# A change to a kernel

A Trainium2 kernel in raw Bass. Each change is traced through the code before it is run; then its result is given, and at the end why.

## The inputs

From the reference program:

~~~python
kernel_name = 'mk_sandwich_d1_jaxref_r8_afa092'
_drawn_inputs = setup_inputs
def setup_inputs(seed: int=0):
    np.random.seed(seed)
    _w = jnp.asarray
    def _L0_attn_setup():
        import jax, jax.numpy as jnp
        import numpy as np
        B, S, E, H = (4, 512, 128, 16)
        D = E // H
        def _phi(x):
            return jax.nn.elu(x) + 1.0
        key = jax.random.key(seed)
        k1, k2, k3 = jax.random.split(key, 3)
        x = jax.random.normal(k1, (B, S, E), dtype=jnp.float32)
        W_qkv = jax.random.normal(k2, (E, 3 * E), dtype=jnp.float32) * E ** (-0.5)
        b_qkv = jnp.zeros((3 * E,), dtype=jnp.float32)
        W_proj = jax.random.normal(k3, (E, E), dtype=jnp.float32) * E ** (-0.5)
        b_proj = jnp.zeros((E,), dtype=jnp.float32)
        return {'x': x, 'W_qkv': W_qkv, 'b_qkv': b_qkv, 'W_proj': W_proj, 'b_proj': b_proj}
    _L0_attn_in = _L0_attn_setup()
    def _L0_ffn_setup():
        import jax, jax.numpy as jnp
        import numpy as np
        EPS = 1e-05
        LN_EPS = 1e-05
        NUM_EXPERTS = 8
        TOP_K = 2
        HIDDEN = 128
        INTER = 256
        def _swiglu(x, wg, wu, wd):
            return jax.nn.silu(x @ wg) * (x @ wu) @ wd
        key = jax.random.key(seed)
        ks = jax.random.split(key, 10)
        B, S, H, I, E = (8, 512, HIDDEN, INTER, NUM_EXPERTS)
        std_h = 1.0 / np.sqrt(H)
        std_i = 1.0 / np.sqrt(I)
        return {'x': jax.random.normal(ks[0], (B, S, H), dtype=jnp.float32), 'ln_scale': jnp.ones((H,), dtype=jnp.float32), 'ln_bias': jnp.zeros((H,), dtype=jnp.float32), 'gate_w': jax.random.normal(ks[1], (E, H), dtype=jnp.float32) * 0.01, 'Wg': jax.random.normal(ks[2], (E, H, I), dtype=jnp.float32) * std_h, 'Wu': jax.random.normal(ks[3], (E, H, I), dtype=jnp.float32) * std_h, 'Wd': jax.random.normal(ks[4], (E, I, H), dtype=jnp.float32) * std_i, 'sWg': jax.random.normal(ks[5], (H, I), dtype=jnp.float32) * std_h, 'sWu': jax.random.normal(ks[6], (H, I), dtype=jnp.float32) * std_h, 'sWd': jax.random.normal(ks[7], (I, H), dtype=jnp.float32) * std_i}
    _L0_ffn_in = _L0_ffn_setup()
    _d = {'L0_attn_x': _L0_attn_in['x'], 'L0_attn_W_qkv': _L0_attn_in['W_qkv'], 'L0_attn_b_qkv': _L0_attn_in['b_qkv'], 'L0_attn_W_proj': _L0_attn_in['W_proj'], 'L0_attn_b_proj': _L0_attn_in['b_proj'], 'L0_ffn_ln_scale': _L0_ffn_in['ln_scale'], 'L0_ffn_ln_bias': _L0_ffn_in['ln_bias'], 'L0_ffn_gate_w': _L0_ffn_in['gate_w'], 'L0_ffn_Wg': _L0_ffn_in['Wg'], 'L0_ffn_Wu': _L0_ffn_in['Wu'], 'L0_ffn_Wd': _L0_ffn_in['Wd'], 'L0_ffn_sWg': _L0_ffn_in['sWg'], 'L0_ffn_sWu': _L0_ffn_in['sWu'], 'L0_ffn_sWd': _L0_ffn_in['sWd']}
    _x0 = _d['L0_attn_x']
    _d['L0_attn_x'] = jax.random.normal(jax.random.fold_in(jax.random.key(seed), 1), (8, 1024, 128), dtype=_x0.dtype)
    del _x0
    return _d
def setup_inputs(seed=0):
    import zlib
    import numpy as np
    out = dict(_drawn_inputs(seed))
    spreads = {'L0_attn_b_qkv': (0.0, 0.1),
     'L0_attn_b_proj': (0.0, 0.1),
     'L0_ffn_ln_scale': (1.0, 0.2),
     'L0_ffn_ln_bias': (0.0, 0.1)}
    factors = {}
    for name, (base, spread) in spreads.items():
        noise = np.random.default_rng([zlib.crc32(name.encode()), seed]).standard_normal(out[name].shape)
        drawn = base * np.exp(spread * noise) if base else spread * noise
        out[name] = jnp.asarray(drawn.astype(out[name].dtype))
    for name, factor in factors.items():
        out[name] = (out[name] * factor).astype(out[name].dtype)
    return out
~~~

## The kernel

This version passes the check below. Parts that the changes do not touch are left out, as marked.

~~~python
import concourse.bass as bass
from concourse import mybir
from contextlib import ExitStack
import functools
import itertools
import math
P = 128
E = 128
B, S = 8, 1024
NT = S // P
HEADS, D = 16, 8
INTER = 256
IC = INTER // P
NE = 8
TOK = B * S
W = 2 * P
CAP = TOK + W
ROW = E + 16
QU = 8
HALF = QU // 2
YB = 4
MIX = 4
LISTS = 6
N1 = LISTS * QU
N2 = 24
TABLE = N1 + N2
UNITS = TABLE - 1
HALVES = TABLE // HALF
GROUPS = TABLE // QU
SLOTS = NE * CAP + NE * W
PADS = 2 * (NE * W + NE * W)
TILES = 2
WSLOTS = 4
RING = 4
X_AHEAD = 3
BORDER_ROWS = {N1 - 3: (), N1 - 2: (N1,), N1 - 1: (N1 + 1,), N1: (N1 + 2, N1 + 3)}
BORDER_PACK = N1 - 2
DOWN_AFTER = 2
SLOTS_C = 4
LANES = 4
SEG = 3 * NE
ORDER = ("e", "e", "e", "s", "s", "e", "e", "s", "s", "e", "e", "e")
L_ORDER = ("e", "e", "e", "e", "s", "s", "s", "s", "e", "e", "e", "e")
PER_STEP = len(ORDER)
PLAIN_STEP = B + 1
# ... lines 46 to 54 stand in the diff
L_X1_OF_SLOT = {7: range(0, 2), 8: range(2, 4), 9: range(4, 6), 10: range(6, 7), 11: range(7, 8)}
# ... lines 56 to 62 stand in the diff
WARM = 10
COLUMNS_AT = 2
FILL_FIRST = 15
FILL_LAST = 10
PHI_NEXT_AT = (20, 23)
PHI_1_AT = (5, 9, 13, 16, 20)
THIRD = 0.375
X_STATS_AT = (16, 17, 18, 19, 21, 22, 24, 25)
PHI_AT = (15, 17, 20, 23, 25, 26, 29)
WEIGHTS_AT = (17, 19, 22, 23, 24, 25, 27)
ROUTER_AT = tuple(range(43, 59))
PRODUCTS_AT = (40, 47, 58, 66)
SLOTS_AT = (59, 60, 61, 62)
TABLE_AT = tuple(range(1, 36))
RANK_AT = 4
PACK_AT = 5
HEAD = ("d", "x", "k", "k", "d", "x", "k", "k")
MIX_AHEAD = 2
SUMS_SLOT = 1
ATTN_SLOT = (2, 2, 3, 3)
U_SLOT = (2, 3)
L_U_SLOT = (4, 4)
L_LOGITS_SLOT = 4
LOGITS_SLOT = 3
RANK_SLOT = 9
XN_SLOT = 10
Q_SLOT = 11
U_OF_SLOT = 1
L_U_OF_SLOT = 4
XN_OF_SLOT = {3: range(0, 1), 4: range(1, 3), 5: range(3, 4), 6: range(4, 6), 7: range(6, 7), 8: range(7, 8)}
FIRST_XNORM = 4
STAGES = 7
ROWS_AT = (4, 5)
LAST_ROWS_AT = {2: (0, 1), 3: (2, 3), 4: (4, 5), 5: (6, 7)}
TABLE_FIRST = 14
C_LOAD_AT = (58, 59, 60, 62, 63)
# ... lines 99 to 106 stand in the diff
EXP_SLOT = {B - 1: PER_STEP - 2, B: 5}
E_WEIGHTS_AT = (81, 82, 83, 84, 85)
L_WEIGHTS_AT = (68, 69, 70, 71, 81)
Y_EVERY = 4
LAST_ROWS_FROM = PLAIN_UNIT - 1
Y_BEHIND = 3
XNT_AT = 6
Q_AT = 6
XN_TILES = {1: range(0, 4), 2: range(4, 6), 4: range(6, 8)}
EXP_AT = 5
M_SPINE = 90
M_PHI_AT = (0, 1, 5, 8, 13, 18, 25)
M_X_STATS_AT = (41, 43, 45, 47, 49, 51, 52, 54, 56)
M_WEIGHTS_AT = (2, 3, 4, 6, 7, 9)
M_TAILS_AT = (10, 11, 12, 14, 15, 16, 17, 19, 20)
M_HIDDEN_AT = (25, 33, 38, 48, 53, 58, 62, 66, 70, 76, 80, 86)
M_TABLE_AT = tuple(range(21, 63))
M_ROUTER_AT = tuple(range(54, 71))
M_SLOTS_AT = (78, 79, 81, 82, 83)
L_SPINE = 124
L_HIDDEN_AT = (8, 13, 19, 25, 59, 66, 74, 82, 92, 102, 112, 122)
L_TABLE_AT = tuple(range(33, 48)) + tuple(range(83, 118))
L_ROUTER_AT = tuple(range(50, 67))
L_SLOTS_AT = (75, 76, 77, 78, 79)
P_STRAND = 9
KEEP = 2 * NT * E + NT
def program(nc, x, w_qkv, b_qkv, w_proj, b_proj, ln_scale, ln_bias, gate_w, wg, wu, wd, swg, swu, swd, out):
    f32, f32r, bf16, i32 = mybir.dt.float32, mybir.dt.float32r, mybir.dt.bfloat16, mybir.dt.int32
    ALU, ACT, AX = mybir.AluOpType, mybir.ActivationFunctionType, mybir.AxisListType
    ds = bass.ds
    x_v = x.rearrange("b (p t) f -> b p (t f)", t=NT)
    out_v = out.rearrange("b (p t) f -> b p (t f)", t=NT)
    wgu_dram = nc.dram_tensor("wgu_dram", (NE, P, 2 * INTER), f32, kind="Internal").ap()
    slots_dram = nc.dram_tensor("slots_dram", (SLOTS, ROW), f32, kind="Internal").ap()
    routed_dram = nc.dram_tensor("routed_dram", (2 * TOK + PADS, E), f32, kind="Internal").ap()
    routed_v = routed_dram[0:2 * TOK, :].rearrange("(b p t) f -> b p (t f)", b=B, p=P)
    ctx = ExitStack()
    with ctx:
        def sb(name, shape, dt=f32):
            return ctx.enter_context(nc.sbuf_tensor(name, shape, dt))
        def pb(name):
            return ctx.enter_context(nc.psum_tensor(name, [P, 512], f32))
        def sem(name):
            return ctx.enter_context(nc.semaphore(name))
        wqkv = sb("wqkv", [P, 3 * E])
        wgu = [sb("wgu_slots", [P, NE, 2 * INTER]), sb("pair_rows", [P, NE, 2 * INTER])]
        wdn = sb("wdn", [P, NE, IC * E])
        swgu = sb("swgu", [P, 2 * INTER])
        swdn = sb("swdn", [P, IC * E])
        means = sb("means", [P, IC * (NE + 1)])
# ... lines 157 to 199 left out
        sum_a, gap_a, mean_a = (sb(f"{i}_a", [P, NT]) for i in ("sum", "gap", "mean"))
        sum_r, gap_r, mean_r, var_r = (sb(f"{i}_r", [P, 2 * NT]) for i in ("sum", "gap", "mean", "var"))
# ... lines 202 to 244 left out
        to = sb("to", [P, SEG])
# ... lines 246 to 271 left out
        sq, r_t = sb("sq", [P, B, NT]), sb("r_t", [P, B - SUMMED, NT])
        r_c = sb("r_c", [P, len(C_GROUPS), 2 * NT])
        bank_t = [pb("bank_t0"), pb("bank_t1")]
        bank_p = [pb("bank_p0"), pb("bank_p1")]
        bank_g = [pb("bank_g0"), pb("bank_g1")]
        bank_h = [pb("bank_h0"), pb("bank_h1")]
        ring = [bank_g[0], bank_h[0], bank_g[1], bank_h[1]]
        gate_banks, up_banks = [bank_g[0], bank_p[0]], [bank_h[0], bank_p[1]]
        row_banks, y_banks = [bank_g[1], bank_t[0]], [bank_h[1], bank_t[1]]
        alone_row_banks, alone_y_banks = [bank_g[1], bank_p[0]], [bank_h[1], bank_p[1]]
# ... lines 282 to 302 left out
        sq_ready, tail_ps, sq_done = sem("sq_ready"), sem("tail_ps"), sem("sq_done")
# ... lines 304 to 308 left out
        dve_passed, pool_passed = sem("dve_passed"), sem("pool_passed")
        att_sb, pq_sb, pk_sb, kvm_sb = sem("att_sb"), sem("pq_sb"), sem("pk_sb"), sem("kvm_sb")
        x1_done = sem("x1_done")
        r_ready, oh_ready, slots_ready = sem("r_ready"), sem("oh_ready"), sem("slots_ready")
        hid_sb, yi_sb = sem("hid_sb"), sem("yi_sb")
        shid_sb = sem("shid_sb")
        pads_ready, table_ready = sem("pads_ready"), sem("table_ready")
        res_ready = sem("res_ready")
        lane_out = [sem("lane_out0"), sem("lane_out1"), sem("lane_out2"), sem("lane_out3")]
        pads_in = sem("pads_in")
        xb_in = [sem(f"xb_in{i}") for i in range(QU)]
        y_out = [[sem(f"y_out{i}_{t}") for t in range(TILES)] for i in range(YB)]
        stored = sem("stored")
        minus_set = sem("minus_set")
        pair_in = [sem(f"pair_in{i}") for i in range(SLOTS_C)]
        last_in = [sem(f"last_in{i}") for i in range(QUARTERS)]
        pair_sum, pair_read = sem("pair_sum"), sem("pair_read")
        def of(b, n, k=0):
            return b * n + k
        def is_int(b):
            return isinstance(b, int)
        def w_unit(i):
            return wgu[0][:, i % WSLOTS, :]
        def pair(b):
            places = [work[:, 1 + 2 * i:3 + 2 * i, :].rearrange("p a n -> p (a n)") for i in range(2)]
            places += [pad_rows[:, :, :].rearrange("p e n -> p (e n)")[:, 0:2 * NT * E], u_rows_[:, :, :, :].rearrange("p a t n -> p (a t n)")[:, 0:2 * NT * E]]
            return places[b % SLOTS_C].rearrange("p (t c n) -> p t c n", c=2, n=E)
        def kept(b, a, z):
            return keep[:, ds(b, 1), a:z].rearrange("p b n -> p (b n)")
        def u_bank(i):
            return bank_t[1 - i]
        def gate_bank(k):
            return gate_banks[k % 2 if k >= PLAIN else 0]
        def up_bank(k):
            return up_banks[k % 2 if k >= PLAIN else 0]
        def row_bank(n):
            if n < ALONE_UNIT:
                return row_banks[0]
            return (row_banks if n >= PLAIN_UNIT else alone_row_banks)[n % 2]
        def y_bank(n):
            if n < ALONE_UNIT - DOWN_AFTER:
                return y_banks[0]
            return (y_banks if n >= PLAIN_UNIT else alone_y_banks)[n % 2]
        def sy_bank(m, half):
            return alone_y_banks[half] if m == B - 1 else y_banks[0]
        def kv_bank(f, i):
            return (bank_g[0], bank_h[0], bank_p[0], bank_p[1])[i] if f >= MIX else bank_p[i % 2]
        def down_block(i):
            if i < IC:
                return swdn[:, i * E:(i + 1) * E]
# ... lines 359 to 365 stand in the diff
        def order(j):
            return ORDER if j + MIX < B else L_ORDER
        def slot_of(n):
            if n >= PLAIN_UNIT:
                return PLAIN + n - PLAIN_UNIT
            j, i = divmod(n, QU)
            return j * PER_STEP + [at for at, what in enumerate(order(j)) if what == "e"][i]
        def slots_of(step):
            j, shared, unit = step - MIX, 0, (step - MIX) * QU
            for i, what in enumerate(order(j) if step < PLAIN_STEP else ("e",) * QU):
                k = j * PER_STEP + i
                if what == "e":
                    yield k, unit, None
                    unit += 1
                else:
                    yield k, None, (shared // 2, shared % 2)
                    shared += 1
        def rows_before(n):
            return BORDER_ROWS.get(n, range(n + X_AHEAD, min(n + X_AHEAD + 1, UNITS)))
        def own_ring(m):
            return 0 <= m < MIX - 1
        def has(b):
            return 0 <= b < B
        block = ctx.enter_context(nc.Block())
        @block.sync
        def _(sp):
            def load_x(b):
                if b >= 2:
                    sp.wait_ge(x_loaded[b % 2], 16 * (b // 2))
                sp.dma_start(kept(b, 0, NT * E), x_v[b, :, :]).then_inc(x_loaded[b % 2], 16)
            load_x(0)
            sp.dma_start(wqkv[:, :], w_qkv).then_inc(qkv_loaded, 16)
            sp.dma_start(bias_row[:, :], b_qkv.rearrange("(a n) -> a n", a=1)).then_inc(qkv_loaded, 16)
            sp.dma_start(gate_t[:, :], gate_w.rearrange("e f -> f e"), allow_slow_non_contiguous=True).then_inc(w_loaded, 16)
            sp.dma_start(ln_sc[:, :], ln_scale.rearrange("(f a) -> f a", a=1)).then_inc(w_loaded, 16)
            sp.dma_start(ln_bi[:, :], ln_bias.rearrange("(f a) -> f a", a=1)).then_inc(w_loaded, 16)
            load_x(1)
            sp.dma_start(swgu[:, 0:INTER], swg).then_inc(sw_loaded, 16)
            sp.dma_start(swgu[:, INTER:2 * INTER], swu).then_inc(sw_loaded, 16)
            sp.dma_start(swdn[:, :].rearrange("p (c n) -> p c n", c=IC), swd.rearrange("(c p) n -> p c n", p=P)).then_inc(sw_loaded, 16)
            load_x(2)
            load_x(3)
            for h in range(2):
                e = slice(h * NE // 2, (h + 1) * NE // 2)
                stage = gu_stage[:, h, :].rearrange("p (e n) -> p e n", e=NE // 2)
                sp.dma_start(stage[:, :, 0:INTER], wg[e, :, :].rearrange("e p n -> p e n")).then_inc(ew_loaded, 16)
                sp.dma_start(stage[:, :, INTER:2 * INTER], wu[e, :, :].rearrange("e p n -> p e n")).then_inc(ew_loaded, 16)
            for e in range(NE):
                sp.dma_start(wdn[:, e, :].rearrange("p (c n) -> p c n", c=IC), wd[e, :, :].rearrange("(c p) n -> p c n", p=P)).then_inc(ew_loaded, 16)
            sp.wait_ge(ew_loaded, 16 * (4 + NE))
# ... lines 416 to 453 left out
                sp.wait_ge(res_ready, i + 1)
                sp.dma_start(out_v[b, :, :], kept(b, 0, NT * E)).then_inc(stored, 16)
            def store_last():
                mid = NT // 2 * E
                for i, (a, z) in enumerate(((0, mid), (mid, 2 * mid))):
                    sp.wait_ge(res_ready, B + i)
                    sp.dma_start(out_v[B - 1, :, a:z], kept(B - 1, a, z)).then_inc(stored, 16)
            def rows_landed(batches):
                for lane in lane_out:
                    sp.wait_ge(lane, 16 * (2 * NT // LANES) * batches)
            def y_landed(units):
                for place in range(YB):
                    for done in y_out[place]:
                        sp.wait_ge(done, 16 * len([n for n in range(units) if n // HALF % YB == place]))
            sp.wait_ge(table_ready, 1)
            sp.wait_ge(w_out, 32)
            for n in range(WSLOTS):
                load_weights(n)
            rows_landed(2)
            for n in range(QU):
                load_unit(n)
            for n in range(UNITS - WSLOTS):
                j, i = divmod(n, QU)
                sp.wait_ge(up_ps, slot_of(n) + 1)
                if i == QU - WSLOTS and j < LISTS:
                    sp.wait_ge(table_ready, j + 2)
                load_weights(n + WSLOTS)
                if n in PADS_AT:
                    load_pads(PADS_AT[n])
                for half in range(2):
                    if j < LISTS - 1 and i == ROWS_AT[half]:
                        sp.wait_ge(table_ready, j + 2)
                        sp.wait_ge(yi_sb, 2 * j + half + 1)
                        rows_landed(min(j + 3, B))
                        for at in range(half * HALF, half * HALF + HALF):
                            load_unit((j + 1) * QU + at)
                if j == LISTS - 1 and i in LAST_ROWS_AT:
                    sp.wait_ge(table_ready, j + 2)
                    sp.wait_ge(yi_sb, 2 * j + LAST_ROWS_AT[i][0] // HALF + 1)
                    sp.wait_ge(pads_in, 16 * NE)
                    rows_landed(B)
                    for at in LAST_ROWS_AT[i]:
                        load_unit((j + 1) * QU + at)
                if N1 <= n < UNITS - QU:
                    if i % HALF == 0:
                        sp.wait_ge(yi_sb, n // HALF + 1)
                    load_unit(n + QU)
                if n == C_LOAD_AT[0]:
                    y_landed(FIRST_DONE)
# ... lines 503 to 509 stand in the diff
            for i, b in enumerate(STORES):
                store(b, i)
            store_last()
            sp.wait_ge(stored, 16 * (B + 1))
        @block.gpsimd
        def _(pool):
            g = nc.gpsimd
            n = [0]
            def link(ins):
                n[0] += 1
                ins.then_inc(setup, 1)
            link(g.memset(ident[:, :], 0.0))
            link(g.memset(ones[:, :], 1.0))
            link(g.memset(ones_bf[:, :], 1.0))
            link(g.memset(tri[:, :], 1.0))
            link(g.memset(head_mask[:, :], 1.0))
            link(g.memset(lower[:, :, :], 1.0))
            link(g.memset(took[:, 0:1], 0.0))
            link(g.memset(done[:, :], 0.0))
            link(g.memset(ends[:, 0:1], 0.0))
            link(g.memset(starts[:, :], float(NE * ((1 << SHIFT) + CAP))))
            for i in range(2):
                link(g.memset(u_row[i][:, :, E + 4:ROW], 0.0))
            link(g.memset(v1[:, :, E:E + 1], 1.0))
            link(g.memset(total[:, :], 0.0))
            link(g.memset(total_bf[:, :], 0.0))
            link(g.iota(rank_of[:, :], [[-1, NE]], base=NE, channel_multiplier=0, allow_small_or_imprecise_dtypes=True))
            for e in range(NE):
                link(g.memset(region[:, e:e + 1], float(e * CAP)))
            for e in range(NE):
                link(g.memset(expert_key[:, e:e + 1], float(e * ((1 << SHIFT) + CAP))))
            link(g.iota(first_row[:, :], [[W, N2]], base=0, channel_multiplier=0, allow_small_or_imprecise_dtypes=True))
            for i in range(QU):
                link(g.memset(powers[:, i:i + 1], float(NE ** i)))
            link(g.memset(unit_e[:, 0:2], 0.0))
            link(g.iota(tok2[:, :].rearrange("p (b t) -> p b t", b=B), [[2 * S, B], [2, NT]], base=0, channel_multiplier=2 * NT, allow_small_or_imprecise_dtypes=True))
            link(g.iota(unit_no[:, :], [[1, TABLE]], base=0, channel_multiplier=0, allow_small_or_imprecise_dtypes=True))
            pool.wait_ge(setup, n[0])
            link(g.affine_select(out=ident[:, :], in_=ident[:, :], compare_op=ALU.not_equal, fill=1.0, base=0, pattern=[[-1, P]], channel_multiplier=1))
            link(g.affine_select(out=tri[:, :], in_=tri[:, :], compare_op=ALU.is_gt, fill=0.0, base=0, pattern=[[1, P]], channel_multiplier=-1))
            link(g.affine_select(out=lower[:, :, :], in_=lower[:, :, :], compare_op=ALU.is_ge, fill=0.0, base=0, pattern=[[1, SEG], [-1, SEG]], channel_multiplier=0))
            link(g.affine_select(out=head_mask[:, :], in_=head_mask[:, :], compare_op=ALU.is_ge, fill=0.0, base=0, pattern=[[-D, HEADS]], channel_multiplier=1))
            pool.wait_ge(setup, n[0])
            g.affine_select(out=head_mask[:, :], in_=head_mask[:, :], compare_op=ALU.is_ge, fill=0.0, base=D - 1, pattern=[[D, HEADS]], channel_multiplier=-1).then_inc(consts, 1)
            pool.wait_ge(zero_rows, 2)
            link(g.iota(spare_rows[:, :, E:E + 1], [[2, TILES * NE], [0, 1]], base=2 * TOK + 2 * NE * W, channel_multiplier=2 * TILES * NE, allow_small_or_imprecise_dtypes=True))
            link(g.iota(pad_rows[:, :, E:E + 1], [[2 * P, TILES * NE], [0, 1]], base=2 * TOK, channel_multiplier=2, allow_small_or_imprecise_dtypes=True))
            pool.wait_ge(setup, n[0])
            pool.sem_inc(spares, 1)
# ... lines 559 to 590 left out
        def _(pe):
            mm = nc.tensor.matmul
            pe.wait_ge(consts, 1)
            def gate_sums():
                pe.wait_ge(setup_ps, 1)
                mm(bank_h[0][:, 0:NE], ones[:, :], gate_s[:, :], start=True, stop=True)
                mm(bank_h[0][:, NE:2 * NE], ln_bi_w[:, :], gate_t[:, :], start=True, stop=True).then_inc(setup_ps, 1)
            def attn(k, uses):
                pe.wait_ge(kvm_sb, of(k, 1, 1))
                pe.wait_ge(pq_sb, of(k, 2, 2))
                for i in uses:
# ... lines 602 to 605 left out
                    for h in range(2):
                        t = 2 * i + h
                        mm(bank_p[i % 2][:, 256 * h:256 * h + E + HEADS], pqT[:, t * P:(t + 1) * P], kvm[:, :], start=h == 0, stop=False)
                    sums = bank_p[i % 2][:, :].rearrange("p (h n) -> p h n", h=2)[:, :, E:E + HEADS]
                    mm(sums, ones_bf[:, 0:P], eps_z[:, :, :], start=False, stop=True).then_inc(attn_ps, 1)
            def transpose_xn(f, halves=range(2)):
                pe.wait_ge(xn_act, of(f, 1, 1))
                for i in halves:
# ... lines 614 to 625 left out
                    for t in range(4 * i, 4 * i + 4):
                        last = nc.tensor.transpose(bank_t[i][:, (t % 4) * P:(t % 4 + 1) * P], xn[:, t, 0:E], ident[:, :])
                    last.then_inc(xnT_ps, 1)
            def queries(f):
                for i in range(2):
# ... lines 631 to 633 left out
                    mm(bank_p[i][:, :], wqkv[:, 0:E], xnT[:, i * 512:(i + 1) * 512], start=True, stop=True).then_inc(q_ps, 1)
# ... lines 635 to 651 left out
            def sums(f):
                for t in range(NT):
                    if t % 2 == 0:
                        pe.wait_ge(pk_sb, of(f, 4, t // 2 + 1))
                    last = mm(bank_t[0][:, 0:E + 1], pk[:, t, :], v1[:, t, 0:E + 1], start=t == 0, stop=t == NT - 1)
                last.then_inc(sum_ps, 1)
            def shared(m, par, stage, tiles=range(4)):
# ... lines 659 to 661 left out
                first = m == 0 and half == 0
# ... lines 663 to 666 left out
                if first and stage == 0:
# ... lines 668 to 677 left out
                if stage in (2, 5):
                    gate_up(1, 0)
                    if not first:
                        pe.wait_ge(sy_sb, of(m, 2, half))
                    gate_up(1, 1)
                if stage in (4, 6):
                    if first:
# ... lines 685 to 699 left out
            def logits(k):
                for t in range(NT):
                    if t % 4 == 0:
                        pe.wait_ge(uT_sb, of(k, 2, t // 4 + 1))
                    last = mm(bank_t[1][:, t * NE:(t + 1) * NE], uT[:, t * P:(t + 1) * P], gate_c[:, :], start=True, stop=True)
                last.then_inc(logit_ps, 1)
            def ranks(m):
                pe.wait_ge(oh_ready, of(m, 1, 1))
                o = bank_t[1][:, 64:64 + (NT + 1) * NE]
# ... lines 709 to 714 left out
            def fill(bank, products):
                for _ in range(products):
                    mm(bank[:, 0:P], ident[:, :], ident[:, :], start=True, stop=True)
            def step(s, par):
# ... lines 719 to 721 left out
                if m == 0:
                    fill(bank_h[1], FILL_FIRST)
# ... lines 724 to 795 left out
            def mixed(s):
                m, first = s - 1, (s - MIX) * QU
# ... lines 798 to 800 left out
                kv, heads, rows = itertools.count(), itertools.count(first - DOWN_AFTER), itertools.count(first)
                if not has(s):
                    pe.wait_ge(att_sb, 4 * B)
                for what in HEAD:
                    if what == "d" and first:
                        n = next(heads)
                        down(n, e[n - first])
# ... lines 808 to 812 left out
                def down_of(i):
                    k_, n_, piece_ = slots[i]
                    if n_ is not None:
                        down(n_, e[n_ - first])
                    elif piece_[1]:
                        shared_down(k_, m, piece_[0])
                for i, (k, n, piece) in enumerate(slots):
# ... lines 820 to 841 left out
                    if piece is None:
                        if n + MIX_AHEAD < first + QU:
# ... lines 844 to 858 left out
            fill(bank_h[1], COLUMNS_AT)
            pe.wait_ge(qkv_loaded, 16 * 2)
            mm(bank_g[0][:, 0:3 * E], ones[:, :], wqkv[:, :], start=True, stop=False)
            pe.wait_ge(bias_ready, 2)
            mm(bank_g[0][:, 0:3 * E], ones[0:1, :], bias_row[:, :], start=False, stop=True).then_inc(column_ps, 1)
            fill(bank_h[1], WARM - COLUMNS_AT)
# ... lines 865 to 915 left out
            for b in range(SUMMED, B):
                sum_routed(b)
        @block.scalar
        def _(act):
            A = nc.scalar.activation
            def xnT_of(f, halves=range(2)):
                for i in halves:
                    act.wait_ge(xnT_ps, of(f, 2, i + 1))
                    A(xnT[:, i * 512:(i + 1) * 512], bank_t[i][:, :], ACT.Identity, bias=ones[:, 0:1]).then_inc(xnT_sb, 1)
            def exps_q(f):
                for i in range(2):
                    act.wait_ge(q_ps, of(f, 2, i + 1))
                    A(q_e[:, i, :], bank_p[i][:, :], ACT.Exp, bias=minus1[:, 0:1]).then_inc(q_exp, 1)
# ... lines 929 to 1041 left out
            def mixed(s):
                m, first = s - 1, (s - MIX) * QU
# ... lines 1044 to 1048 left out
                kv, heads, rows = itertools.count(), itertools.count(first - DOWN_AFTER), itertools.count(first)
                for what in HEAD:
                    if what == "d" and first:
# ... lines 1052 to 1057 left out
                def down_read(i):
                    _, n_, piece_ = slots[i]
# ... lines 1060 to 1063 left out
                for i, (k, n, piece) in enumerate(slots):
# ... lines 1065 to 1071 left out
                    if n is not None and n + MIX_AHEAD < first + QU:
# ... lines 1073 to 1089 left out
            def c_norm(b):
                g = [b >= first for first, _ in C_GROUPS].count(True) - 1
                act.wait_ge(rc_ready, g + 1)
                for t in range(NT):
                    y = kept(b, (NT + t) * E, (NT + t + 1) * E)
                    at = (b - C_GROUPS[g][0]) * NT + t
                    ins = A(y, y, ACT.Copy, scale=r_c[:, g, at:at + 1])
                ins.then_inc(y_normed, 1)
            def early_squares():
                for b in range(SUMMED):
                    if b >= 2:
                        act.wait_ge(sq_ready, b - 1)
                    place = (v1, xn)[b % 2]
                    for t in range(NT):
                        if t % 4 == 0:
                            act.wait_ge(pair_read, 2 * b + t // 4 + 1)
                        ins = A(place[:, t, 0:E], kept(b, (NT + t) * E, (NT + t + 1) * E), ACT.Square, accum_out=sq[:, b, t:t + 1])
                        if t == NT - 1:
                            ins.then_inc(sq_ready, 1)
                        yield
            def squares(b):
                i = b - SUMMED
                place = hid_s[:, i, :, :] if i < 2 else act_s[:, :, :]
                n_t = NT // len(sum_banks(b))
                for t in range(NT):
                    if t % n_t == 0:
                        act.wait_ge(tail_ps, 2 * i + t // n_t + 1)
                    ins = A(place[:, t // 4, t % 4 * E:(t % 4 + 1) * E], summed(b, t), ACT.Square, accum_out=sq[:, b, t:t + 1])
                    if t == NT - 1 or b == B - 1 and t == NT // 2 - 1:
                        ins.then_inc(sq_done, 1)
            def plain(n):
                for row in rows_before(n):
                    x_of(row)
                silu_of(slot_of(n))
                if n >= N1 or n - DOWN_AFTER >= PLAIN_UNIT:
                    y_of(n - DOWN_AFTER)
            pieces = early_squares()
            for s in range(MIX, PLAIN_STEP):
                mixed(s)
            for i in range(DOWN_AFTER):
                y_of(PLAIN_UNIT - DOWN_AFTER + i)
            for i in range(X_AHEAD):
                x_of(PLAIN_UNIT + i)
            for n in range(PLAIN_UNIT, N1):
                plain(n)
            for n in range(N1, UNITS):
                plain(n)
                for _ in range(SQUARES_AT.get(n, 0)):
                    next(pieces, None)
# ... lines 1139 to 1152 stand in the diff
            base, n = [0], [0]
            def inc(ins):
                n[0] += 1
                ins.then_inc(dve, 1)
                return n[0]
            def wait(k=None):
                dv.wait_ge(dve, base[0] + (n[0] if k is None else k))
            def link(ins):
                inc(ins)
                wait()
            def rsqrt(dst, var, t):
                k = inc(v.tensor_scalar(dst.bitcast(i32), var.bitcast(i32), -0.5, float(0x5f3759df), ALU.mult, ALU.add))
                yield
                wait(k)
                k = inc(v.tensor_tensor(t, dst, dst, ALU.mult))
                yield
                wait(k)
                k = inc(v.tensor_tensor(t, t, var, ALU.mult))
                yield
                wait(k)
                k = inc(v.scalar_tensor_tensor(out=t, in0=t, scalar=-10.0 / 3.0, in1=t, op0=ALU.add, op1=ALU.mult))
                yield
                wait(k)
                k = inc(v.scalar_tensor_tensor(out=dst, in0=t, scalar=5.0, in1=dst, op0=ALU.add, op1=ALU.mult))
                yield
                wait(k)
                k = inc(v.tensor_tensor(t, dst, dst, ALU.mult))
                yield
                wait(k)
                k = inc(v.scalar_tensor_tensor(out=t, in0=t, scalar=-0.5 * THIRD ** 3, in1=var, op0=ALU.mult, op1=ALU.mult))
                yield
                wait(k)
                k = inc(v.scalar_tensor_tensor(out=dst, in0=t, scalar=1.5 * THIRD, in1=dst, op0=ALU.add, op1=ALU.mult))
                yield
                wait(k)
            def tile_stats(src, st):
                for t in range(NT):
                    k = inc(v.bn_stats(st(t), src(t)))
                    if t < NT - 1:
                        yield
                return k
            def moments(st, mean2, sums, gap, var, eps, k):
                wait(k)
                inc(v.scalar_tensor_tensor(out=sums, in0=st[:, :, 2], scalar=eps, in1=st[:, :, 5], op0=ALU.add, op1=ALU.add))
                k = inc(v.tensor_tensor(gap, st[:, :, 1], st[:, :, 4], ALU.subtract))
                yield
                inc(v.tensor_tensor(mean2, st[:, :, 1], st[:, :, 4], ALU.add))
                wait(k)
                k = inc(v.scalar_tensor_tensor(out=gap, in0=gap, scalar=0.25, in1=gap, op0=ALU.mult, op1=ALU.mult))
# ... lines 1202 to 1218 left out
            def bias_into_weights():
                dv.wait_ge(column_ps, 1)
                v.scalar_tensor_tensor(out=wqkv[:, :], in0=bank_g[0][:, 0:3 * E], scalar=-1.0 / E, in1=wqkv[:, :], op0=ALU.mult, op1=ALU.add).then_inc(bias_in, 1)
            def weights_setup():
# ... lines 1223 to 1228 left out
                v.tensor_copy(gate_b[:, :], bank_h[0][:, NE:2 * NE])
                v.scalar_tensor_tensor(out=gate_c[:, :], in0=bank_h[0][:, 0:NE], scalar=-1.0 / E, in1=gate_s[:, :], op0=ALU.mult, op1=ALU.add).then_inc(setup_ps, 1)
                yield
            def phi(f):
                for i in range(2):
                    dv.wait_ge(q_exp, of(f, 2, i + 1))
                    v.scalar_tensor_tensor(out=pqT[:, i * 512:(i + 1) * 512], in0=q_e[:, i, :], scalar=1.0, in1=bank_p[i][:, :],
# ... lines 1236 to 1244 left out
                v.tensor_tensor(kvm[:, 0:E].rearrange("p (h m) -> p h m", m=D), bank_t[0][:, 0:E].rearrange("p (h m) -> p h m", m=D),
                                head_mask[:, :].unsqueeze(2).to_broadcast([P, HEADS, D]), ALU.mult)
                v.tensor_scalar(kvm[:, E:E + HEADS], head_mask[:, :], bank_t[0][:, E:E + 1], None, ALU.mult).then_inc(kvm_sb, 1)
# ... lines 1248 to 1262 left out
            def attention(f):
                for i in range(4):
                    dv.wait_ge(attn_ps, of(f, 4, i + 1))
                    a = bank_p[i % 2][:, :].rearrange("p (h n) -> p h n", h=2)
# ... lines 1267 to 1331 left out
            def router(m, par):
                dv.wait_ge(logit_ps, of(m, 1, 1))
                c = inc(v.tensor_tensor(lg[:, :, :], bank_t[1][:, 0:NT * NE].rearrange("p (t e) -> p t e", e=NE), bc(r_4[:, :]), ALU.mult))
# ... lines 1335 to 1396 left out
            def slots(m, par):
                dv.wait_ge(rank_ps, of(m, 1, 1))
                wait(total_at[0])
                if m == B - 2:
                    inc(v.tensor_copy(cnt6[:, :], bank_t[1][:, 128:128 + NE]))
                cnt_at[0] = inc(v.tensor_copy(cnt[:, :], bank_t[1][:, 128:128 + NE]))
                v.tensor_tensor(pos[:, :, :], bank_t[1][:, 64:128].rearrange("p (t e) -> p t e", e=NE), per_e(region[:, :]), ALU.add).then_inc(rank_read, 1)
# ... lines 1404 to 1564 left out
            def step(s, par):
# ... lines 1566 to 1573 left out
                if s == 0:
                    for _ in side[0][0]:
                        for _ in range(FIRST_XNORM):
                            next(side[1][0], None)
                for i, _ in enumerate(main(s, par)):
# ... lines 1579 to 1584 left out
                for strand, _ in side:
                    for _ in strand:
                        pass
            def hiddens(s):
                for k, _, _ in slots_of(s):
# ... lines 1590 to 1594 left out
            def mixed(s, par):
# ... lines 1596 to 1612 left out
                for strand in (spine, *(strand for strand, _ in side)):
                    assert next(strand, side) is side
            for i, _ in enumerate(x_first(0, 0)):
# ... lines 1616 to 1623 left out
            for _ in weights_setup():
                pass
            for s in range(MIX):
                for _ in step(s, s % 2):
                    pass
# ... lines 1629 to 1650 left out
            def unit(n):
                if n % HALF == 0:
                    for _ in tails(n // HALF):
                        pass
                hidden(slot_of(n))
            def c_adds(b):
                routed, shared = pair(b), kept(b, NT * E, 2 * NT * E).rearrange("p (t n) -> p t n", n=E)
                half = [slice(0, NT // 2), slice(NT // 2, NT)]
                dv.wait_ge(pair_in[b % SLOTS_C], 16 * (b // SLOTS_C + 1))
                for h in range(2):
                    v.tensor_tensor(routed[:, half[h], 0, :], routed[:, half[h], 0, :], routed[:, half[h], 1, :], ALU.add).then_inc(pair_sum, 1)
                    yield
                for h in range(2):
                    dv.wait_ge(pair_sum, 2 * b + h + 1)
                    v.tensor_tensor(shared[:, half[h], :], shared[:, half[h], :], routed[:, half[h], 0, :], ALU.add).then_inc(pair_read, 1)
                    yield
            def root(r, sums, var, t):
                wait(inc(v.tensor_scalar(var, sums, 1.0 / E, LN_EPS, ALU.mult, ALU.add)))
                yield from rsqrt(r, var, t)
            def c_scale(g):
                first, batches = C_GROUPS[g]
                n_t = batches * NT
                dv.wait_ge(sq_ready, first + batches)
                yield from root(r_c[:, g, 0:n_t], sq[:, first:first + batches, :].rearrange("p b t -> p (b t)"), ve[:, 0:n_t], nt_[:, 0:n_t])
                dv.sem_inc(rc_ready, 1)
            def c_out(b, r, y_of, tiles=range(NT)):
                dv.wait_ge(x1_shifted, b + 1)
                for t in tiles:
                    x1 = kept(b, t * E, (t + 1) * E)
                    ins = v.scalar_tensor_tensor(out=x1, in0=y_of(t), scalar=r[:, t:t + 1], in1=x1, op0=ALU.mult, op1=ALU.add)
                    if t < tiles[-1]:
                        if t % 2:
                            yield
                ins.then_inc(res_ready, 1)
                yield
            def c_add_out(b):
                dv.wait_ge(y_normed, b - FUSED + 1)
                dv.wait_ge(x1_shifted, b + 1)
                v.tensor_tensor(kept(b, 0, NT * E), kept(b, 0, NT * E), kept(b, NT * E, 2 * NT * E), ALU.add).then_inc(res_ready, 1)
                yield
            def routed_sum(b, t):
                return kept(b, (NT + t) * E, (NT + t + 1) * E)
            def weave(a, z):
                for _ in itertools.zip_longest(a, z):
                    yield
            def own_root(b, tiles):
                t = slice(tiles.start, tiles.stop)
                yield from root(r_t[:, b - SUMMED, t], sq[:, b, t], ve[:, t], nt_[:, t])
            def routed_out(b):
                g = [b >= first for first, _ in C_GROUPS].count(True) - 1
                at = (b - C_GROUPS[g][0]) * NT
                return c_out(b, r_c[:, g, at:at + NT], functools.partial(routed_sum, b))
            def summed_out(b, tiles=range(NT)):
                return c_out(b, r_t[:, b - SUMMED, :], functools.partial(summed, b), tiles)
            def last_stage():
                yield from c_adds(0)
                yield from c_adds(1)
                yield from c_adds(2)
                yield from weave(c_scale(0), itertools.chain(c_adds(3), c_adds(4)))
# ... lines 1710 to 1727 stand in the diff
                mixed(s, s % 2)
            final = last_table()
            for _ in range(TABLE_FIRST):
                next(final)
            for n_ in range(PLAIN_UNIT, N1):
                unit(n_)
                for _ in range(P_STRAND):
                    next(final, None)
            assert not any(True for _ in final)
            rest = last_stage()
            for n_ in range(N1, UNITS):
                unit(n_)
                for _ in range(C_STRANDS.get(n_, 0)):
                    held = next(rest)
                    assert not held
            for _ in rest:
                pass
_INS = ['L0_attn_x', 'L0_attn_W_qkv', 'L0_attn_b_qkv', 'L0_attn_W_proj', 'L0_attn_b_proj', 'L0_ffn_ln_scale',
        'L0_ffn_ln_bias', 'L0_ffn_gate_w', 'L0_ffn_Wg', 'L0_ffn_Wu', 'L0_ffn_Wd', 'L0_ffn_sWg', 'L0_ffn_sWu', 'L0_ffn_sWd']
def kernel(**inputs):
    import numpy as _np
    import concourse.bacc as _bacc
    from concourse import mybir as _mybir
    from concourse.bass_utils import run_bass_kernel_spmd as _run
    nc = _bacc.Bacc("TRN2", target_bir_lowering=False, num_devices=1)
    arrays, args = {}, []
    for name in _INS:
        a = _np.ascontiguousarray(inputs[name])
        arrays[f"in_{name}"] = a
        args.append(nc.dram_tensor(f"in_{name}", a.shape, _mybir.dt.from_np(a.dtype), kind="ExternalInput").ap())
    args.append(nc.dram_tensor("out_dram", (B, S, E), _mybir.dt.float32, kind="ExternalOutput").ap())
    program(nc, *args)
    r = _run(nc, [arrays], core_ids=[0])
    return r.results[0]["out_dram"]
~~~

## The check

Each version is built for the chip and then run in the instruction-level simulator with its race detector on. The run must end, and the outputs must be finite and agree with the reference within bounds. A version can fail by a data race, a semaphore race, a deadlock, NaN or inf, wrong values, a read of memory that it has not written, or a refusal by the build. The simulator fills memory that was never written with NaN and refuses most reads of bytes that still belong to an earlier tile.

## Change 1, to the kernel above

~~~diff
--- before.py
+++ after.py
@@ -46,9 +46,9 @@
 PLAIN = (PLAIN_STEP - MIX) * PER_STEP
 PLAIN_UNIT = (PLAIN_STEP - MIX) * QU
 ALONE_UNIT = (B - MIX) * QU
-C_GROUPS = ((0, 1), (1, 2), (3, 2), (5, 1))
+C_GROUPS = ((0, 1), (1, 2), (3, 2))
 FUSED = 2
-STORES = (0, 1, 2, 4, 5, 6, 3)
+STORES = (0, 1, 4, 2, 3, 5, 6)
 X1_TILES = {2: range(0, 2), 3: range(2, 5), 4: range(5, 6), 5: range(6, 8)}
 X1_OF_SLOT = {5: range(0, 2), 6: range(2, 3), 7: range(3, 4), 8: range(4, 5), 9: range(5, 6), 10: range(6, 7), 11: range(7, 8)}
 CENTRE_AT = (0, 1, 2, 3, 4, 5)
@@ -56,7 +56,7 @@
 SIGNS_AT, BIAS_AT = 8, 18
 FIRST = 5
 FIRST_DONE = N1 + NE
-SECOND_DONE = 64
+SECOND_DONE = 63
 LN_EPS = 1e-5
 EPS = 1e-5
 SHIFT = 17
@@ -99,8 +99,7 @@
 C_STRANDS = {60: 3, 61: 3, 62: 3, 63: 3, 64: 3, 65: 3, 66: 2, 67: 4, 68: 3, 69: 3, 70: 2}
 SQUARES_AT = {61: 2, 62: 4, 63: 4, 64: 4, 65: 4, 66: 4, 67: 5, 68: 5, 69: 4, 70: 4}
 QUARTERS = 4
-SUMMED = B - 2
-BY_UNITS = 5
+SUMMED = B - 3
 PADS_AT = {36: range(0, 1), 37: range(1, 2), 38: range(2, 3), 39: range(3, 4), 40: range(4, 6), 41: range(6, 8)}
 L_PADS_AT = (82, 83, 84)
 L_RANK_SLOT = 7
@@ -359,7 +358,7 @@
             return wdn[:, (i - IC) // IC, (i - IC) % IC * E:((i - IC) % IC + 1) * E]
         scaled = wgu[1][:, :, :].rearrange("p e n -> p (e n)").rearrange("p (c n) -> p c n", n=E)
         def sum_banks(b):
-            return ((bank_g[0], bank_p[0]), (bank_h[0], bank_p[1], bank_t[1], bank_h[1]))[b - SUMMED]
+            return ((bank_g[1], bank_t[0]), (bank_g[0], bank_p[0]), (bank_h[0], bank_p[1], bank_t[1], bank_h[1]))[b - SUMMED]
         def summed(b, t):
             n_t = NT // len(sum_banks(b))
             return sum_banks(b)[t // n_t][:, t % n_t * E:(t % n_t + 1) * E]
@@ -503,7 +502,7 @@
                 if n in C_LOAD_AT:
                     load_pair(C_LOAD_AT.index(n))
             y_landed(SECOND_DONE)
-            for b in range(BY_UNITS, B - 1):
+            for b in range(SUMMED, B - 1):
                 load_pair(b)
             y_landed(UNITS)
             load_last_pair()
@@ -1139,14 +1138,12 @@
             for n in range(UNITS - DOWN_AFTER, UNITS):
                 y_of(n)
             act.wait_ge(hid_sb, PLAIN + UNITS - PLAIN_UNIT)
-            for _ in range(BY_UNITS * NT - sum(SQUARES_AT.values())):
+            for _ in range(SUMMED * NT - sum(SQUARES_AT.values())):
                 next(pieces)
             c_norm(2)
-            for _ in pieces:
-                pass
-            squares(SUMMED)
             c_norm(3)
-            squares(SUMMED + 1)
+            for b in range(SUMMED, B):
+                squares(b)
         @block.vector
         def _(dv):
             v = nc.vector
@@ -1710,18 +1707,19 @@
                 yield from routed_out(0)
                 yield from c_scale(1)
                 yield True
-                yield from routed_out(1)
-                yield from weave(c_scale(2), c_adds(5))
+                yield from weave(c_scale(2), routed_out(1))
+                yield from routed_out(4)
                 yield from c_add_out(2)
-                yield from weave(c_scale(3), routed_out(4))
+                yield from c_add_out(3)
                 dv.wait_ge(sq_done, 1)
-                yield from weave(own_root(B - 2, range(NT)), routed_out(5))
-                yield from summed_out(B - 2)
-                yield from c_add_out(3)
+                yield from own_root(5, range(NT))
+                yield from summed_out(5)
+                dv.wait_ge(sq_done, 2)
+                yield from own_root(6, range(NT))
                 first, second = range(NT // 2), range(NT // 2, NT)
-                dv.wait_ge(sq_done, 2)
-                yield from own_root(B - 1, first)
                 dv.wait_ge(sq_done, 3)
+                yield from weave(own_root(B - 1, first), summed_out(6))
+                dv.wait_ge(sq_done, 4)
                 yield from weave(own_root(B - 1, second), summed_out(B - 1, first))
                 yield from summed_out(B - 1, second)
             for s in range(MIX, PLAIN_STEP):
~~~

### Trace

1. The diff, hunk by hunk.
 - `C_GROUPS` loses `(5, 1)`, so `r_c` has 3 groups instead of 4. `STORES` becomes `(0, 1, 4, 2, 3, 5, 6)`.
 - `SECOND_DONE` goes from 64 to 63, which changes the value SP waits for on the `y_out` semaphores.
 - `SUMMED` goes from 6 to 5 and `BY_UNITS` (5) is removed. `r_t` becomes `[P, 3, NT]`.
 - `sum_banks` gains `(bank_g[1], bank_t[0])` for batch 5.
 - SP loads pairs `range(SUMMED, B - 1)`, still 5 and 6.
 - The ACT tail drops the remaining `pieces` and runs `squares` for 5, 6 and 7.
 - DVE `last_stage` drops `c_adds(5)`, `c_scale(3)` and `routed_out(5)`, and adds `summed_out(5)` and the waits on `sq_done` up to 4.

2. Groups and stores. `c_scale(g)` waits `sq_ready` at 1, 3 and 5. `early_squares` covers `range(5)` and increments once per batch, reaching 5. For batch 4, `routed_out(4)` takes g = 2 and at = (4-3)*8 = 8, inside 2*NT = 16. `c_norm(2)` waits `rc_ready` 2 and `c_norm(3)` waits 3; the three `c_scale` calls supply them. The `res_ready` order on DVE is 0, 1, 4, 2, 3, 5, 6, which is `STORES` element by element. `store_last` then waits B and B+1 = 8 and 9; the two halves of batch 7 give increments 8 and 9. Orders and totals agree.

3. ACT count. `SQUARES_AT` sums to 2 + 5*4 + 5 + 5 + 4 + 4 = 40, and `SUMMED * NT` = 40, so the `next(pieces)` loop runs zero times. The fortieth yield comes after the last `sq_ready` increment, so no increment is lost.

4. Yield count before `yield True`. `c_adds(0..2)` give 12. The weave of `c_scale(0)` (8) with two `c_adds` (8) gives 8. `routed_out(0)` gives 3 + 1 = 4, and `c_scale(1)` gives 8, for 32 in all. `C_STRANDS` sums to 18 + 2 + 4 + 3 + 3 + 2 = 32. The `assert not held` therefore never sees True, and the remainder runs in `for _ in rest`.

5. `squares(b)` for three batches. With i = 0 and n_t = 4 the waits are `tail_ps` 1, 2. With i = 1 they are 3, 4. With i = 2 and four banks, n_t = 2 and the waits are 5 to 8. The increments inside `sum_routed` are left out; one per bank would give 2 + 2 + 4 = 8. `sq_done` rises to 1 after batch 5, 2 after batch 6, and 3 and 4 in batch 7. DVE waits 1, 2, 3, 4 in that order, each ahead of the `own_root` that reads that `sq`. Scratch for i = 2 is `act_s`; its shape is left out, but the branch already exists for it.

6. Does ACT or DVE block the other? ACT does `c_norm(2)`, `c_norm(3)`, then `squares(5)`. DVE supplies `rc_ready` 3 in the weave of `c_scale(2)` and `routed_out(1)`, before any wait on `y_normed` or `sq_done`. `c_add_out(2)` and `c_add_out(3)` wait `y_normed` 1 and 2, which ACT gives without needing later DVE work. No cycle appears.

7. Are bank_g[1] and bank_t[0] free when PE starts `sum_routed(5)`? They are `row_banks` in the plain part: unit 70 uses bank_g[1] and unit 69 uses bank_t[0]. Their readers are the ACT `x_of` copies, whose results the gate and up products of units 69 and 70 consume; the PE wait on them is left out, but those products cannot be right without it. `sum_routed` follows on PE, after the units. The PE-against-ACT collision that the Trainium skill's PSUM page warns of does not show here. On DVE, `summed(5, t)` is read only after `sq_done` 1, hence after ACT's reads of both banks.

8. `own_root` shares `ve` and `nt_`. `own_root(6)` uses columns 0:8 and ends in `wait(k)`, so `own_root(B - 1, first)` overwrites finished reads. The woven `summed_out(6)` reads only `r_t[:, 1]`, which is complete. `c_scale(2)` writes `r_c[:, 2]` while `routed_out(1)` reads `r_c[:, 1]`: disjoint.

9. Pair 5 in place 5 % 4 = 1 was already loaded at this point in the old code. The wait in `load_pair` is left out; `pair_read` from `c_adds(1)` still exists. The removed `c_adds(5)` takes away `pair_read` 11 and 12, and the removed early squares of batch 5 were their printed waiters. Whether an unseen line needs them cannot be read here; pair 6 reuses place 2, read by `c_adds(2)`.

10. Is 63 units enough data for batches up to 6? Seven batches have 2*7*1024 = 14336 rows, or 56 full units of 256. Eight experts can add at most 7 partial units, making 63. If the last table orders its units by segment, as `SEG = 3 * NE` suggests (the code is left out), the bound holds exactly.

11. Does the wait itself prove that units 0 to 62 landed? `y_landed(units)` waits, per place, `16 * len([n for n in range(units) if n // HALF % YB == place])`. With 63, place 3 holds n = 12-15, 28-31, 44-47 and 60-62, which is 15 units, so each `y_out[3][t]` is waited to 240. Unit 63 has 63 // 4 = 15 and 15 % 4 = 3: it increments the same two semaphores by 16. The total after it is 256.

12. Could unit 63's scatter be in flight at that moment? Before this wait SP has passed n = 60 in its loop, with `sp.wait_ge(yi_sb, n // HALF + 1)`, that is 16, so `yi` of the half 60-63 is written to SBUF. SP has also waited for the up product of unit 66. Nothing in SP's wait holds the scatter of 63 back, and nothing orders it after the wait. The scatters of 60 to 63 sit on the same semaphore. The Trainium skill's DMA page says that DMAs on one engine are not ordered in completion, and that with two in flight on one semaphore a wait can pass on the later one's increments. So 240 can be met with part of unit 62 outstanding and part of 63 counted.

13. How did 56 and 64 stand? Both are multiples of HALF = 4, so the wait takes whole groups. The next increments of place 3 would come from unit 76, which does not exist. For place 0 at 64, units 64-67 reuse that place's rows of y, and a safe reuse needs the scatters of 48-51 landed first. The cut at 63 falls inside a group, where no buffer reuse gives an order. A wait between the scatters of one half in the omitted gpsimd lines 559 to 590 would close this; they cannot be read.

14. Weighing. Counts, banks, orders and scratch close. What remains is `y_landed(63)`: a wait that the increments of unit 62 or of unit 63 can meet, followed by `load_pair(5)` and `load_pair(6)` reading `routed_dram`. Values would probably still be right in a simulated schedule, so the forecast is a semaphore race reported at that wait. The doubt is whether unseen gpsimd waits serialise the scatters of one half.

Verdict before the run: it fails with a semaphore race (chance of passing: 36 in 100).

### Result

The version failed with a semaphore race.

~~~text
SemaphoreRace: SP (I-2392) waits for semaphore $197 y_out3_0 >= 240, which can be met by Pool (I-3503) (incremented it to 208), Pool (I-3511) (incremented it to 224), Pool (I-3519) (incremented it to 240) and also by Pool (I-3511) (incremented it to 224), Pool (I-3519) (incremented it to 240), Pool (I-3527) (incremented it to 256): on hardware the wait may pass after either.
~~~

## Trying a fix

Steps 11 to 13 found this. In the message, I-3503, I-3511 and I-3519 raise y_out3_0 to 208, 224 and 240 for units 60 to 62; I-3527 is unit 63's increment to 256. SECOND_DONE = 63 set it off; 64 counts all four, and FIRST_DONE is already whole.

~~~diff
--- before.py
+++ after.py
@@ -57,5 +57,5 @@
 FIRST = 5
 FIRST_DONE = N1 + NE
-SECOND_DONE = 63
+SECOND_DONE = 64
 LN_EPS = 1e-5
 EPS = 1e-5
~~~

With 64, every place waits for 256. Place 3 then has no further increment, since unit 76 does not exist; place 0 goes on with units 64 to 67, which reuse its buffers as before the change. Pairs 5 and 6 still lie within the landed units. The remaining risk is a fault hidden so far: the reused banks bank_g[1] and bank_t[0], act_s as scratch, or the left-out body of load_pair. The printed orders close, which outweighs it. Chance of passing: 85 in 100.

The patched version passed the check.

The run confirms that waiting for 64 units clears the race, and no second fault showed; the patched version was not run on a chip. It cures the fault and keeps the rest of the change. It gives up letting the loads of pairs 5 and 6 start before unit 63 has landed. Tying the message's instructions to units 60 to 63 rests on left-out Pool lines. Besides place 0, place 1 also goes on, with units 68 to 70. That the increments of both come after those the wait counts rests on the reuse of the y buffers, whose Pool lines are left out.

## Why change 1 failed

The rule is on the Trainium skill's DMA page: with two DMAs in flight on one semaphore, early completions of the later one fill the count of the earlier, seen on trn2 as stale reads. Before the change the wait covered whole groups of `HALF` units, so no later unit of the same group could stand in for one it counted. A chip can therefore load rows that have not landed; not run.

The trace in hindsight. Step 11 decided it, and step 12 supplied the rule.

Steps 12 and 14 name units 62 and 63; the message exchanges the increments to 208 and 256, likely those of units 60 and 63.

The result settles the doubt of step 13: no wait in the omitted gpsimd lines closes the race. Steps 5, 7, 9 and 10 leaned on left-out lines or a guess about unit order. The patched version keeps the lines of steps 5, 7 and 9 unchanged and passes the check, but as it waits for 64 units it does not test the bound of 63 in step 10.

To carry over. When a constant that sets how many DMAs a wait covers is changed, count its increments per semaphore and see whether a further DMA on the same semaphore can be in flight before the counted ones have landed, with nothing that orders it after the wait. With the semaphores and the Pool order as they stand here, a cut inside a group of `HALF` units leaves such a DMA.
